# A change to a kernel

A Trainium2 kernel in raw Bass for eight cores. Each change is traced through the code before it is run; then its result is given, and at the end why.

## The inputs

From the reference program:

~~~python
kernel_name = 'mk_flamingo_gated_d1_seqx_r8_214b67'
~~~

The reference program's inputs, by name, type and shape, before any split over the cores:

~~~text
x: float32 [32, 64, 256]
ctx_2048: float32 [32, 64, 256]
g_xattn: float32 [1]
g_ffn: float32 [1]
L0_xattn_Wq: float32 [512, 64]
L0_xattn_Wkv: float32 [1024, 64]
L0_xattn_Wout: float32 [64, 512]
L0_xattn_bout: float32 [64]
L0_ffn_gate_w: float32 [8, 256]
L0_ffn_w1: float32 [8, 128, 256]
L0_ffn_w2: float32 [8, 256, 128]
L0_ffn_w3: float32 [8, 128, 256]
L0_ffn_ws1: float32 [128, 256]
L0_ffn_ws2: float32 [256, 128]
L0_ffn_ws3: float32 [128, 256]
~~~

## The kernel

This version passes the check below. Parts that the changes do not touch are left out, as marked.

~~~python
from contextlib import ExitStack
import numpy as np
import concourse.bass as bass
from concourse import mybir
F32 = mybir.dt.float32
F32R = mybir.dt.float32r
ALU = mybir.AluOpType
ACT = mybir.ActivationFunctionType
AX = mybir.AxisListType
CORES = 8
P = 128
B_ALL, C, N = 32, 64, 256
B = B_ALL // CORES
HEADS, DH = 8, 64
E_ROUTED, INTER = 8, 128
EXPERTS = E_ROUTED + 1
D = N
PAIRS = B // 2
TOK = B * C
JB = N // P
DB = D // P
EPS = 1e-5
LAG = 2
SECONDS_AFTER = {4: [0], 5: [1], 6: [2, 3], 7: [4], 8: [5, 6], 9: [7], 10: [8]}
SPLIT_AFTER = {4: [2], 5: [3, 4], 6: [5], 7: [6]}
ADDED_AFTER = {3: [0], 4: [1], 5: [2], 6: [3], 7: [4], 8: [5]}
LATE = EXPERTS - 2
EARLY = 4
BUSY = {"start": 18, "products": 3, "keys": 4, "weights": 0, "values": 0, "tokens": 4}
G_BUFS = LAG + 1
SPLIT_IN = {1: [0], 2: [1], 3: [2], 4: [3], 5: [4, 5], 6: [6], 7: []}
AT_ONCE = 1
W_COLS = 2 * DB * INTER + D
UC = C + 1
K_ID, K_SEL, K_EARLIER = 0, P, P + 2
K_GATE = K_EARLIER + E_ROUTED ** 2
K_BO = K_GATE + 2
K_ROUTE = K_BO + 1
K_COLS = K_ROUTE + DB * E_ROUTED
HALF = HEADS // 2
HALVES, DUOS = 2 * B, 4 * B
LAST = B - 1
TURNS = range(1, HALVES)
MAX_ROWS = C + 2
COLS = 64
GROUPS = [(0, 1, 2), (3, 4, 5), (6, 7)]
LAST_GROUPS = [(0, 1), (2, 3), (4,), (5,), (6,), (7,)]
NG = len(GROUPS)
LAST_BANKS = NG * LAST + len(LAST_GROUPS) - 2
RING_PAIRS = 3
def uses_in(n):
    scores, maxima, keys = -n % RING_PAIRS, (1 - n) % RING_PAIRS, (2 - n) % RING_PAIRS
    other = [("Y", 0, keys)] if n == HALVES - 3 else [("V", n // 2, keys)] if n % 2 == 0 else []
    if n == 1:
        uses = [("S", 2 * n + 3, maxima), ("G", n + 2, keys), ("P", 2 * n + 1, scores), ("M", n + 1, keys), ("S", 2 * n + 4, maxima)]
    else:
        uses = [("P", 2 * n, scores), ("G", n + 2, keys), ("S", 2 * n + 3, maxima), ("M", n + 1, scores if other else keys)]
        uses += [*other, ("S", 2 * n + 4, maxima), ("P", 2 * n + 1, scores)]
    if n == HALVES - 2:
        uses += [("X", 0, maxima)]
    many = {"P": DUOS, "S": 2 * HALVES, "G": HALVES, "V": B, "M": HALVES, "Y": 1, "X": 1}
    return [((use, i), pair) for use, i, pair in uses if i < many[use] and (use, i) not in HEAD]
HEAD = {("G", 0): 0, ("S", 0): 1, ("S", 1): 2, ("G", 1): 0, ("M", 0): 2, ("P", 0): 1, ("V", 0): 2, ("S", 2): 0, ("P", 1): 1,
        ("S", 3): 2, ("G", 2): 0, ("M", 1): 1, ("S", 4): 1, ("P", 2): 2}
PAIRS_USED = [*HEAD.items()] + [use for n in TURNS for use in uses_in(n)]
RING, PAIR_OF = [[used[k] for used in PAIRS_USED] for k in range(2)]
RING_AT = {use: n for n, use in enumerate(RING)}
EARLIER = [max((m for m in range(n) if PAIR_OF[m] == PAIR_OF[n]), default=None) for n in range(len(RING))]
def groups_of(b):
    return GROUPS if b < LAST else LAST_GROUPS
def group_of(b, h):
    grp = [h in heads for heads in groups_of(b)].index(True)
    return groups_of(b)[grp], NG * b + grp
def normed(m):
    return m + 1 if m < NG * LAST else NG * LAST + LAST_GROUPS[m - NG * LAST][-1] + 1
def shape_constants():
    k = np.zeros((P, K_GATE), np.float32)
    k[:, K_ID:K_ID + P] = np.eye(P)
    for p in range(2):
        k[[p, C + p], K_SEL + p] = 1
    k[:, K_EARLIER:K_GATE] = np.tri(E_ROUTED, k=-1).reshape(-1)
    return k
def need(eng, sem, value):
    if value > 0:
        eng.wait_ge(sem, value)
def build(nc, wqk, wvo, small, xc, xres, w_all, out):
    with ExitStack() as stack:
        def sb(name, shape, dt=F32):
            return stack.enter_context(nc.sbuf_tensor(name, shape, dt))
        def sem(name):
            return stack.enter_context(nc.semaphore(name))
# ... lines 92 to 135 left out
        xt = sb("xt", [P, DB, TOK])
        xth = sb("xth", [P, DB, TOK], F32R)
        xtl = sb("xtl", [P, DB, TOK], F32R)
        logit = sb("logit", [P, PAIRS, E_ROUTED])
        top = sb("top", [P, PAIRS])
# ... lines 141 to 153 left out
        ring_banks = stack.enter_context(nc.psum_tensor("ring_banks", [P, RING_PAIRS, 2, 512], F32))
        pa_banks = stack.enter_context(nc.psum_tensor("pa_banks", [P, 2, 512], F32))
        pa = [pa_banks[:, t, :] for t in range(2)]
        phu = [ring_banks[:, 2, 0, :], ring_banks[:, 2, 1, :], ring_banks[:, 0, 1, :], ring_banks[:, 1, 1, :]]
        def gate_of(e):
            return phu[e % len(phu)][:, 0:TOK]
        def up_of(e):
            return phu[(e + (e == EXPERTS - 1)) % len(phu)][:, TOK:2 * TOK]
        def by_tokens(e):
            return phu[e].rearrange("p (t m i) -> p t m i", t=PAIRS, i=INTER)
        def by_pairs(t):
            return t.rearrange("p (t i) -> p t i", t=PAIRS)
        def gate_and_up(e):
            return [by_tokens(e)[:, :, m, :] for m in range(2)] if e < EARLY else [by_pairs(gate_of(e)), by_pairs(up_of(e))]
        py = [pa, [ring_banks[:, q, 0, :] for q in range(2)]]
        def result_of(e, t):
            return (phu[2 + t] if e == LATE else py[t][min(e, LATE) % 2])[:, 0:D]
        mprod = ring_banks[:, 2, :, 0:HEADS // 4 * C].rearrange("p i (k c) -> p i k c", c=C)
        nprod = pa_banks[:, :, 0:HEADS // 2 * C].rearrange("p o (k c) -> p o k c", c=C)
        wvo_in, small_in, x0_in, c0_in, xc1_in, xc_in, xr_in = (sem(f"{n}_in") for n in ("wvo", "small", "x0", "c0", "xc1", "xc", "xr"))
        wqk_in = [sem(f"wqk_in{i}") for i in range(2)]
# ... lines 175 to 196 left out
        cl_done = sem("cl_done")
        ring_filled = sem("ring_filled")
        kh_done = sem("kh_done")
        kl_done = sem("kl_done")
# ... lines 201 to 216 left out
        tn_done = sem("tn_done")
        turn_filled = sem("turn_filled")
        xt_done = sem("xt_done")
        xth_done = sem("xth_done")
        xtl_done = sem("xtl_done")
        lg_done = sem("lg_done")
        hidden_turned = sem("hidden_turned")
# ... lines 224 to 239 left out
        ghi_done = sem("ghi_done")
        glo_done = sem("glo_done")
        glo_late = sem("glo_late")
        comb_done = sem("comb_done")
        y2_filled = [sem(f"y2_filled{t}") for t in range(PAIRS)]
        ys_done = sem("ys_done")
        y2_done = [sem(f"y2_done{t}") for t in range(PAIRS)]
        out_done = sem("out_done")
        def rows_of(g):
            return slice(C * g, C * g + C)
        def ring_of(use, i):
            return ring_banks[:, PAIR_OF[RING_AT[use, i]], :, :]
        def filled(eng, use, i):
            eng.wait_ge(ring_filled, RING_AT[use, i] + 1)
        def turned_rows(t):
            return (ring_of("X", t) if t < PAIRS - 1 else pa_banks)[:, 0:DB, 0:P]
        def by_duos(t):
            return t[:, :, :].rearrange("r (i p g) c -> r p i (g c)", p=2, g=2)
        def by_halves(t):
            return t.rearrange("r p (i g) c -> r p i (g c)", g=2)
        def w1_of(w, m, db):
            return w[:, (m * DB + db) * INTER:(m * DB + db + 1) * INTER]
        def w13_of(w, db):
            return w[:, 0:2 * DB * INTER].rearrange("p (m d i) -> p d m i", m=2, i=INTER)[:, db, :, :]
        def split_of(e):
            return (glo_early, e + 1) if e < EARLY else (glo_done, e - EARLY + 1) if e < LATE else (glo_late, e - LATE + 1)
        def w2_of(w):
            return w[:, 2 * DB * INTER:]
        def sums_bank(m):
            return ring_banks[:, m - LAST_BANKS, 0, :] if m >= LAST_BANKS else pa[m % 2]
        def group_units(t, heads):
            return t[:, 0:len(heads) * JB * UC].rearrange("p (k c) -> p k c", c=UC)
        def sums_of(t):
            return ring_banks[:, 0, 0, 0:N] if t == PAIRS - 1 else ring_of("Y", t)[:, 0, 0:N]
        def logits_of(t):
            return ring_banks[:, 1, 0, E_ROUTED * t:E_ROUTED * (t + 1)]
        ZEROS = 2 + 2
        block = stack.enter_context(nc.Block())
# ... lines 278 to 298 left out
        def _(pe):
            def keep_busy(times, banks):
                for _ in range(times):
                    pe.matmul(banks[0:1, 0, 0:N], zeros[:, :], zeros[:, :].broadcast_to([P, N]), start=True, stop=True)
            def key_projections(i):
                pe.wait_ge(wqk_in[i], 16)
                for k in range(2 * i, 2 * i + 2):
                    for odd in range(2):
                        rows = rows_of(odd)
                        mm = pe.matmul(mprod[rows, i, k - 2 * i, :], wqk_s[rows, k, 0:C], wqk_s[rows, k, C:2 * C], start=True, stop=True)
                mm.then_inc(mprod_done, 1)
            def value_projections():
                pe.wait_ge(wvo_in, 16)
                for k in range(HEADS // 2):
                    for to in range(2):
                        for odd in range(2):
                            rows = rows_of(odd)
                            mm = pe.matmul(nprod[rows_of(to), odd, k, :], wvo_s[rows, k, 0:C], wvo_s[rows, k, C:2 * C], start=True, stop=True)
                mm.then_inc(nprod_done, 1)
            order = iter(RING)
            def ring(use, i):
                if (use, i) not in RING_AT:
                    return
                assert next(order) == (use, i)
                turn = RING_AT[use, i]
                if EARLIER[turn] is not None:
                    last, j = RING[EARLIER[turn]]
                    pe.wait_ge(*{"P": (exp_done, j + 1), "S": (max_done, j + 1), "G": (kl_done, j + 1), "V": (u_done, j + 1),
                                 "M": (mi_done, j + 1), "Y": (res_done, j + 1), "X": (xt_done, j + 1)}[last])
                product = {"P": duo_scores, "S": hi_scores, "G": keys, "V": values, "M": max_rows, "Y": turn_sums, "X": turn_tokens}[use]
                product(ring_of(use, i), i).then_inc(ring_filled, 1)
            def keys(banks, m):
                b, i = divmod(m, 2)
                if m == 0:
# ... lines 333 to 344 left out
            def values(banks, b):
                if b == 0:
                    keep_busy(BUSY["weights"], banks)
                    pe.wait_ge(nl_done, 1)
                pe.wait_ge(cl_done, b + 1)
                for step, (rows_t, w) in enumerate(((ch, nh), (ch, nl), (cl, nh))):
                    for jb in range(JB):
                        rows = rows_of(jb)
                        mm = pe.matmul(banks[:, jb, :], rows_t[b][rows, P * jb:P * jb + P], w[rows, :, :].rearrange("r h c -> r (h c)"),
                                       start=(step == 0), stop=(step == 2))
                return mm
            def hi_scores(banks, s):
                m, ib = divmod(s, JB)
                b = m // 2
                if s == 0:
                    keep_busy(BUSY["keys"], banks)
                pe.wait_ge(kh_done, m + 1)
                pe.wait_ge(xh_done, b + 1)
# ... lines 363 to 368 left out
            def max_rows(banks, m):
                if m == 0:
                    keep_busy(BUSY["values"], banks)
                pe.wait_ge(max_done, JB * (m + 1))
                if m == 0:
                    pe.wait_ge(consts_done, 1)
                    pe.wait_ge(zero_done, ZEROS)
                for ib in range(JB):
                    for s in range(2):
                        rows = rows_of(s)
                        mm = pe.matmul(banks[0:MAX_ROWS, s, C * ib:C * ib + C], nmax[m % 2][rows, ib, 0:MAX_ROWS], ident_r[rows, C * s:C * s + C], start=True, stop=True)
                return mm
            def duo_products(banks, d):
                m, p = divmod(d, 2)
                b = m // 2
                pe.wait_ge(kl_done, m + 1)
                pe.wait_ge(xl_done, b + 1)
                for step, (w, moving) in enumerate(((kh, xh), (kl, xh), (kh, xl))):
                    for jb in range(JB):
                        for g in range(2):
                            rows = rows_of(g)
                            pe.matmul(banks[:, g, N * jb:N * jb + N], w[m % 3][rows, p, P * jb:P * jb + P], moving[b][rows, :],
                                      start=(step == 0 and jb == 0), stop=False)
            def duo_scores(banks, d):
                m, p = divmod(d, 2)
                if d not in (0, 2):
                    duo_products(banks, d)
                pe.wait_ge(mi_done, m + 1)
                if d == 0:
                    pe.wait_ge(sel_done, 1)
                for g in range(2):
                    rows = rows_of(g)
                    mm = pe.matmul(banks[:, g, :].rearrange("j (b i) -> j b i", i=N), sel[rows, p, :],
                                   mx[m % 2][rows, :].unsqueeze(1).broadcast_to([C, JB, N]), start=False, stop=True)
                return mm
            def weighted(d):
                if not 0 <= d < DUOS:
                    return
                b, k = divmod(d, 4)
                pe.wait_ge(exp_done, d + 1)
                if k == 0:
                    pe.wait_ge(u_done, b + 1)
                for g in range(2):
                    h = 2 * k + g
                    heads, m = group_of(b, h)
                    if h == heads[0] and 2 <= m < LAST_BANKS:
                        pe.wait_ge(norm_done, normed(m - 2))
                    units = group_units(sums_bank(m), heads)
                    for ib in range(JB):
                        for jb in range(JB):
                            for q in range(0, P, COLS):
                                mm = pe.matmul(units[q:q + COLS, JB * heads.index(h) + ib, :], ex[d % 4][:, g, jb, P * ib + q:P * ib + q + COLS], u[b % 2][:, jb, h, :],
                                               start=(jb == 0), stop=(jb == JB - 1))
                    mm.then_inc(av_filled, 1)
            def turn_sums(banks, t):
                pe.wait_ge(acc_done[0], t + 1)
                pe.wait_ge(*((norm_done, NG * LAST + HEADS) if t == PAIRS - 1 else (acc_done[1], t + 1)))
                for ib in range(JB):
                    mm = pe.transpose(sums_of(t)[:, P * ib:P * ib + P], acc[t][:, ib, :, :].rearrange("p b c -> p (b c)"), kst[:, K_ID:K_ID + P])
                return mm
            def turn_tokens(banks, t):
                for db in range(DB):
                    pe.wait_ge(tn_done, DB * t + db + 1)
                    mm = pe.transpose(turned_rows(t)[:, db, :], tn[:, t, P * db:P * db + P], kst[:, K_ID:K_ID + P])
                    if db < DB - 1:
                        mm.then_inc(turn_filled, 1)
                return mm
            def route(t):
                pe.wait_ge(xt_done, t + 1)
                for db in range(DB):
                    gate_t = kst[:, K_ROUTE + E_ROUTED * db:K_ROUTE + E_ROUTED * (db + 1)]
                    mm = pe.matmul(logits_of(t), xt[:, db, P * t:P * t + P], gate_t, start=(db == 0), stop=(db == DB - 1))
                return mm
            def hidden_by_tokens(e, t):
                cols, products = slice(P * t, P * t + P), by_tokens(e)[:, t, :, :]
                pe.wait_ge(wl_done, e + 1)
                for db in range(DB):
                    pe.wait_ge(xth_done, DB * t + db + 1)
                    pe.matmul(products, xth[:, db, cols], w13_of(w_hi[e], db), start=(db == 0), stop=False)
                    pe.matmul(products, xth[:, db, cols], w13_of(w_lo[e], db), start=False, stop=False)
                for db in range(DB):
                    pe.wait_ge(xtl_done, DB * t + db + 1)
                    mm = pe.matmul(products, xtl[:, db, cols], w13_of(w_hi[e], db), start=False, stop=(db == DB - 1))
                return mm
            def turn_hidden(e):
                pe.wait_ge(g_done, e + 1)
                for t in range(PAIRS):
                    mm = pe.transpose(phu[e][:, P * t:P * t + P], g[e % G_BUFS][:, P * t:P * t + P], kst[:, K_ID:K_ID + P])
                mm.then_inc(hidden_turned, 1)
            def first(e):
                pe.wait_ge(wl_done, e + 1)
                if e - len(phu) in range(EARLY):
                    pe.wait_ge(glo_early, e - len(phu) + 1)
                else:
                    need(pe, g_done, e - len(phu) + 1 + (e == EXPERTS - 1))
                for m, bank_ in enumerate((gate_of(e), up_of(e))):
                    for db in range(DB):
                        pe.matmul(bank_, w1_of(w_hi[e], m, db), xth[:, db, :], start=(db == 0), stop=False)
                        pe.matmul(bank_, w1_of(w_lo[e], m, db), xth[:, db, :], start=False, stop=False)
                    for db in range(DB):
                        mm = pe.matmul(bank_, w1_of(w_hi[e], m, db), xtl[:, db, :], start=False, stop=(db == DB - 1))
                    if e == EXPERTS - 1 and m == 0:
                        mm.then_inc(gate_filled, 1)
                mm.then_inc(hu_filled, 1)
            pe.wait_ge(nothing_done, 1)
            keep_busy(BUSY["start"], ring_of("G", 0))
            for i in range(2):
                key_projections(i)
            ring("G", 0)
            ring("S", 0)
            ring("S", 1)
            ring("G", 1)
            value_projections()
            pe.wait_ge(max_done, 1)
            duo_products(ring_of("P", 0), 0)
            ring("M", 0)
            ring("P", 0)
            ring("V", 0)
            ring("S", 2)
            ring("P", 1)
            ring("S", 3)
            ring("G", 2)
            weighted(0)
            ring("M", 1)
            pe.wait_ge(max_done, 4)
            duo_products(ring_of("P", 2), 2)
            ring("S", 4)
            ring("P", 2)
            for n in TURNS:
                if n > 1:
                    ring("P", 2 * n)
                if n == 1:
                    ring("S", 2 * n + 3)
                    weighted(1)
                    ring("G", n + 2)
                    ring("P", 2 * n + 1)
                    ring("M", n + 1)
                    ring("S", 2 * n + 4)
                    continue
                ring("G", n + 2)
                ring("S", 2 * n + 3)
                weighted(2 * n - 2)
                weighted(2 * n - 1)
                ring("M", n + 1)
                if n == HALVES - 3:
                    ring("Y", 0)
                if n % 2 == 0:
                    ring("V", n // 2)
                ring("S", 2 * n + 4)
                ring("P", 2 * n + 1)
                if n == HALVES - 2:
                    ring("X", 0)
            weighted(DUOS - 2)
            weighted(DUOS - 1)
            hidden_by_tokens(0, 0)
            turn_sums(None, PAIRS - 1).then_inc(ring_filled, 1)
            for e in range(1, EARLY):
                hidden_by_tokens(e, 0)
            route(0)
            keep_busy(BUSY["tokens"], pa_banks)
            turn_tokens(None, PAIRS - 1).then_inc(ring_filled, 1)
            def second(e):
                pe.wait_ge(*split_of(e))
                if e == 0:
                    pe.wait_ge(lg_done, 1)
                for t in range(PAIRS):
                    if e != LATE:
                        need(pe, (y2_done[0], ys_done)[t], min(e, LATE) - 1)
                    rows, y = slice(P * t, P * t + P), result_of(e, t)
                    pe.matmul(y, gh[e % G_BUFS][:, rows], w2_of(w_hi[e]), start=True, stop=False)
                    pe.matmul(y, gh[e % G_BUFS][:, rows], w2_of(w_lo[e]), start=False, stop=False)
                    mm = pe.matmul(y, gl[e % G_BUFS][:, rows], w2_of(w_hi[e]), start=False, stop=True)
                    mm.then_inc(y2_filled[t], 1)
            for e in range(EARLY):
                hidden_by_tokens(e, PAIRS - 1).then_inc(hu_filled, 1)
                if e == 0:
                    route(PAIRS - 1).then_inc(ring_filled, 1)
                if e >= LAG:
                    turn_hidden(e - LAG)
# ... lines 548 to 555 left out
        def _(act):
            def context_high(b):
                act.wait_ge(*((c0_in, 16) if b == 0 else (xc1_in, 16) if b == 1 else (xc_in, 16)))
                act.activation(ch[b][:, :], xc_s[:, b, 1, :], ACT.Copy).then_inc(ch_done, 1)
            def key_weights_high(i):
                act.wait_ge(mprod_done, i + 1)
                act.activation(mh[:, 2 * i:2 * i + 2, :], mprod[:, i, :, :], ACT.Copy).then_inc(mh_done, 1)
            def value_weights_high():
                act.wait_ge(nprod_done, 1)
                act.activation(by_duos(nh), by_halves(nprod), ACT.Copy).then_inc(nh_done, 1)
            def keys_high(m):
                if not 0 <= m < HALVES:
                    return
                filled(act, "G", m)
                act.activation(kh[m % 3][:, :, :], ring_of("G", m)[:, :, 0:N], ACT.Copy).then_inc(kh_done, 1)
            def max_in(m):
                if not 0 <= m < HALVES:
                    return
                filled(act, "M", m)
                if m < 2:
                    act.wait_ge(mz_done, m + 1)
                act.activation(mx[m % 2][0:MAX_ROWS, :].rearrange("r (b s i) -> r b s i", s=2, i=C),
                               ring_of("M", m)[0:MAX_ROWS, :, 0:JB * C].rearrange("r s (b i) -> r b s i", i=C), ACT.Copy).then_inc(mi_done, 1)
            def expo(d):
                if not 0 <= d < DUOS:
                    return
                filled(act, "P", d)
                need(act, av_filled, 2 * (d - 4) + 2)
                act.activation(ex[d % 4][:, :, :, :].rearrange("j g b i -> j g (b i)"), ring_of("P", d), ACT.Exp).then_inc(exp_done, 1)
            def values_out(b):
                if b >= B:
                    return
                filled(act, "V", b)
                need(act, av_filled, HEADS * (b - 1))
                act.activation(u[b % 2][:, :, :, 0:C], ring_of("V", b).rearrange("p b (h c) -> p b h c", c=C), ACT.Copy).then_inc(u_done, 1)
            def weights_high(e):
                act.wait_ge(w_in[e], 16)
                act.activation(w_hi[e][:, :], w_raw[e][:, :], ACT.Copy).then_inc(wh_done, 1)
            def turned_high(t):
                for db in range(DB):
                    if db < DB - 1:
                        act.wait_ge(turn_filled, (DB - 1) * t + db + 1)
                    elif t < PAIRS - 1:
                        filled(act, "X", t)
                    else:
                        act.wait_ge(ring_filled, len(RING) + 2)
                    act.activation(xth[:, db, P * t:P * t + P], turned_rows(t)[:, db, :], ACT.Copy).then_inc(xth_done, 1)
            def turned(t):
                act.wait_ge(xtl_done, DB * (t + 1))
                act.activation(xt[:, :, P * t:P * t + P], turned_rows(t), ACT.Copy).then_inc(xt_done, 1)
            act.dma_start(xc_s[:, 0, 0, :], xc[:, 0, 0, :]).then_inc(x0_in, 16)
            act.dma_start(xc_s[:, 0, 1, :], xc[:, 0, 1, :]).then_inc(c0_in, 16)
            key_weights_high(0)
            context_high(0)
            key_weights_high(1)
            keys_high(0)
            act.wait_ge(small_in, 16)
            act.activation(sel[:, :, :], kst[:, K_SEL:K_SEL + 2].unsqueeze(2).broadcast_to([P, 2, P]), ACT.Copy).then_inc(sel_done, 1)
            keys_high(1)
            value_weights_high()
            max_in(0)
            context_high(1)
            expo(0)
            values_out(0)
            expo(1)
            keys_high(2)
            max_in(1)
            act.activation(tg[:, :], kst[:, K_GATE:K_GATE + 2], ACT.Tanh).then_inc(tanh_done, 1)
            for n in TURNS:
                expo(2 * n)
                keys_high(n + 2)
                if n > 1:
                    for e in SPLIT_IN[n]:
                        weights_high(e)
                max_in(n + 1)
                if n % 2 == 0:
                    values_out(n // 2)
                if n % 2 and (n + 3) // 2 < B:
                    context_high((n + 3) // 2)
                expo(2 * n + 1)
                if n == 1:
                    weights_high(0)
                if n == HALVES - 2:
                    turned_high(0)
                    turned(0)
            for e in range(HALVES - 1, EXPERTS):
                weights_high(e)
            turned_high(PAIRS - 1)
            turned(PAIRS - 1)
            def tanh_half(e):
                act.wait_ge(*((hu_filled, e + 1) if e < EXPERTS - 1 else (gate_filled, 1)))
                need(act, hs_done, e - 1)
                act.activation(by_pairs(th[e % 2][:, :]), gate_and_up(e)[0], ACT.Tanh, scale=0.5).then_inc(th_done, 1)
            def hidden_high(e):
                act.wait_ge(*((hidden_turned, e + 1) if e < EARLY else (g_done, e + 1)))
                need(act, y2_filled[1], e - G_BUFS + 1)
                act.activation(gh[e % G_BUFS][:, :], phu[e][:, 0:TOK] if e < EARLY else g[e % G_BUFS][:, :], ACT.Copy).then_inc(ghi_done, 1)
            def result_out(e):
                act.wait_ge(y2_filled[1], e + 1)
                act.wait_ge(comb_done, 1)
                need(act, y2_done[1], e - 1)
                act.activation(ys[e % 2][:, :], result_of(e, 1), ACT.Copy, scale=comb[:, 1, e:e + 1]).then_inc(ys_done, 1)
            for e in range(EARLY):
                tanh_half(e)
# ... lines 660 to 677 left out
        def _(dve):
# ... lines 679 to 682 left out
            def stats(b):
                dve.wait_ge(*((x0_in, 16) if b == 0 else (xc1_in, 16) if b == 1 else (xc_in, 16)))
                dve.bn_stats(bn6[:, b, :], xc_s[:, b, 0, :]).then_inc(bn_done, 1)
            def aggregate(b):
                dve.wait_ge(bn_done, b + 1)
                dve.bn_aggr(mv[:, b, :], bn6[:, b, :]).then_inc(stats_done, 1)
            def norm_high(b):
                dve.wait_ge(rstd_done, min(b + 1, 3))
                dve.tensor_scalar(xh[b][:, :], xc_s[:, b, 0, :], mv[:, b, 0:1], rstd[:, b:b + 1], ALU.subtract, ALU.mult).then_inc(xh_done, 1)
            def norm_full(b):
                dve.tensor_scalar(xn[b][:, :], xc_s[:, b, 0, :], mv[:, b, 0:1], rstd[:, b:b + 1], ALU.subtract, ALU.mult).then_inc(xn_done, 1)
            def key_weights_low(i):
                dve.wait_ge(mh_done, i + 1)
                dve.tensor_tensor(ml[:, 2 * i:2 * i + 2, :], mprod[:, i, :, :], mh[:, 2 * i:2 * i + 2, :].bitcast(F32), ALU.subtract).then_inc(ml_done, 1)
            def value_weights_low():
                dve.wait_ge(nh_done, 1)
                dve.tensor_tensor(by_duos(nl), by_halves(nprod), by_duos(nh).bitcast(F32), ALU.subtract).then_inc(nl_done, 1)
            def keys_low(m):
                if not 0 <= m < HALVES:
                    return
                dve.wait_ge(kh_done, m + 1)
                dve.tensor_tensor(kl[m % 3][:, :, :], ring_of("G", m)[:, :, 0:N], kh[m % 3][:, :, :].bitcast(F32), ALU.subtract).then_inc(kl_done, 1)
            def maxima(s):
                if not 0 <= s < 2 * HALVES:
                    return
                m, ib = divmod(s, JB)
                filled(dve, "S", s)
                columns = nmax[m % 2][:, ib, :].rearrange("i (g c) -> i g c", c=C)[:, :, 0:2]
                dve.tensor_reduce(columns, ring_of("S", s).rearrange("i g (p j) -> i g p j", j=N), AX.X, ALU.max, negate=True).then_inc(max_done, 1)
            def denominators(b, grp):
                heads, m = groups_of(b)[grp], NG * b + grp
                dve.wait_ge(av_filled, HEADS * b + heads[-1] + 1)
                at = JB * heads[0]
                dve.reciprocal(rz[:, b, at:at + JB * len(heads)], group_units(sums_bank(m), heads)[:, :, C]).then_inc(rz_done, 1)
            def divide(b, grp):
                heads, m = GROUPS[grp], NG * b + grp
                dve.wait_ge(rz_done, m + 1)
                need(dve, acc_done[b % 2], b // 2)
                units, at = JB * len(heads), JB * heads[0]
                dve.tensor_tensor(o[b % 2].rearrange("p h b c -> p (h b) c")[:, at:at + units, :], group_units(sums_bank(m), heads)[:, :, 0:C],
                                  rz[:, b, at:at + units].unsqueeze(2).broadcast_to([P, units, C]), ALU.mult).then_inc(norm_done, 1)
            def divide_and_add(grp):
                heads, m = groups_of(LAST)[grp], NG * LAST + grp
                dve.wait_ge(rz_done, m + 1)
                for h in heads:
                    need(dve, norm_done, NG * LAST + h if h > 0 else 0)
                    for ib in range(JB):
                        unit, at = JB * heads.index(h) + ib, JB * h + ib
                        total, part, rest = acc[LAST // 2][:, ib, LAST % 2, :], group_units(sums_bank(m), heads)[:, unit, 0:C], rz[:, LAST, at:at + 1]
                        if h == 0:
                            ins = dve.tensor_scalar(total, part, rest, None, ALU.mult)
                        else:
                            ins = dve.scalar_tensor_tensor(out=total, in0=part, scalar=rest, in1=total, op0=ALU.mult, op1=ALU.add)
                    ins.then_inc(norm_done, 1)
            def normalized(d):
                if not 0 <= d < DUOS:
                    return
                b, k = divmod(d, 4)
                if b < LAST:
                    if k > 0:
                        denominators(b, k - 1)
                        divide(b, k - 1)
                else:
                    for grp, heads in enumerate(LAST_GROUPS):
                        if heads[-1] // 2 == k:
                            denominators(b, grp)
                            divide_and_add(grp)
            def residual(t):
                if t < PAIRS - 1:
                    filled(dve, "Y", t)
                else:
                    dve.wait_ge(ring_filled, len(RING) + 1)
                dve.wait_ge(xr_done, 1)
                dve.scalar_tensor_tensor(out=x1[:, t, :], in0=sums_of(t), scalar=tg[:, 0:1], in1=xr[:, t, :],
                                         op0=ALU.mult, op1=ALU.add).then_inc(res_done, 1)
                dve.wait_ge(res_done, t + 1)
                dve.bn_stats(bn6t[:, t, :], x1[:, t, :]).then_inc(bnt_done, 1)
                dve.wait_ge(bnt_done, t + 1)
                dve.bn_aggr(mvt[:, t, :], bn6t[:, t, :]).then_inc(statt_done, 1)
            def token_norm(t):
                dve.wait_ge(rstdt_done, t + 1)
                for db in range(DB):
                    cols = slice(P * db, P * db + P)
                    dve.tensor_scalar(tn[:, t, cols], x1[:, t, cols], mvt[:, t, 0:1], rstdt[:, t:t + 1], ALU.subtract, ALU.mult).then_inc(tn_done, 1)
            def turned_low(t):
                cols = slice(P * t, P * t + P)
                for db in range(DB):
                    dve.wait_ge(xth_done, DB * t + db + 1)
                    dve.tensor_tensor(xtl[:, db, cols], turned_rows(t)[:, db, :], xth[:, db, cols].bitcast(F32), ALU.subtract).then_inc(xtl_done, 1)
            def logits_out():
                dve.wait_ge(ring_filled, len(RING) + 3)
                dve.tensor_copy(logit[:, :, :].rearrange("p t e -> p (t e)"), ring_banks[:, 1, 0, 0:PAIRS * E_ROUTED]).then_inc(lg_done, 1)
            stats(0)
            aggregate(0)
            key_weights_low(0)
            dve.wait_ge(ch_done, 1)
            dve.tensor_tensor(cl[0][:, :], xc_s[:, 0, 1, :], ch[0][:, :].bitcast(F32), ALU.subtract).then_inc(cl_done, 1)
            key_weights_low(1)
            norm_high(0)
            norm_full(0)
            keys_low(0)
            maxima(0)
            maxima(1)
            value_weights_low()
            keys_low(1)
            stats(1)
            aggregate(1)
            maxima(2)
            norm_high(1)
            maxima(3)
            keys_low(2)
            maxima(4)
            for n in TURNS:
                maxima(2 * n + 3)
                keys_low(n + 2)
                if n == HALVES - 2:
                    token_norm(0)
                if n == 2:
                    norm_high(2)
                    norm_full(2)
                if n > 1:
                    normalized(2 * n - 2)
                normalized(2 * n - 1)
                if n == HALVES - 3:
                    residual(0)
                if n == HALVES - 2:
                    turned_low(0)
                maxima(2 * n + 4)
                if n == 1:
                    for b in range(2, B):
                        stats(b)
                    for b in range(2, B):
                        aggregate(b)
                if n == 3:
                    norm_high(B - 1)
                    norm_full(B - 1)
                if n == 4:
                    dve.wait_ge(tanh_done, 1)
                    dve.tensor_tensor(tgb[:, :], tg[:, 0:1], kst[:, K_BO:K_BO + 1], ALU.mult).then_inc(tg_done, 1)
                    dve.tensor_scalar(hgf[:, :], tg[:, 1:2], 0.5, None, ALU.mult).then_inc(tg_done, 1)
                    dve.wait_ge(tg_done, 2)
                    dve.tensor_copy(comb[:, :, 0], hgf[:, :].broadcast_to([P, PAIRS])).then_inc(tg_done, 1)
            normalized(DUOS - 2)
            normalized(DUOS - 1)
            residual(PAIRS - 1)
            token_norm(PAIRS - 1)
            turned_low(PAIRS - 1)
            def hidden_gate(e):
                dve.wait_ge(th_done, e + 1)
                dve.scalar_tensor_tensor(out=by_pairs(hs[e % 2][:, :]), in0=by_pairs(th[e % 2][:, :]), scalar=1.0, in1=gate_and_up(e)[0],
                                         op0=ALU.add, op1=ALU.mult).then_inc(hs_done, 1)
            def hidden_up(e):
                dve.wait_ge(hs_done, e + 1)
                if e == EXPERTS - 1:
                    dve.wait_ge(hu_filled, e + 1)
                if e >= G_BUFS:
                    dve.wait_ge(*split_of(e - G_BUFS))
                dve.tensor_tensor(by_pairs(g[e % G_BUFS][:, :]), by_pairs(hs[e % 2][:, :]), gate_and_up(e)[1], ALU.mult).then_inc(g_done, 1)
            def hidden_low_early(e):
                dve.wait_ge(ghi_done, e + 1)
                dve.tensor_tensor(gl[e % G_BUFS][:, :], phu[e][:, 0:TOK], gh[e % G_BUFS][:, :].bitcast(F32), ALU.subtract).then_inc(glo_early, 1)
            def add_expert(e, t):
                dve.wait_ge(y2_filled[t], e + 1)
                need(dve, y2_done[t], e)
                dve.scalar_tensor_tensor(out=x1[:, t, :], in0=result_of(e, t), scalar=comb[:, t, e:e + 1], in1=x1[:, t, :],
                                         op0=ALU.mult, op1=ALU.add).then_inc(y2_done[t], 1)
            def over_experts(t):
                return t[:, :].unsqueeze(2).broadcast_to([P, PAIRS, E_ROUTED])
            def hidden_low_late(e):
                dve.wait_ge(ghi_done, e + 1)
                dve.tensor_tensor(gl[e % G_BUFS][:, :], g[e % G_BUFS][:, :], gh[e % G_BUFS][:, :].bitcast(F32), ALU.subtract).then_inc(glo_late, 1)
            hidden_gate(0)
            hidden_up(0)
# ... lines 856 to 862 left out
            dve.wait_ge(top_done, 1)
            dve.tensor_tensor(left[:, :, :], logit[:, :, :], over_experts(top), ALU.subtract).then_inc(left_done, 1)
            dve.tensor_tensor(beats[:, :, :, :], others, own, ALU.is_gt).then_inc(beats_done, 1)
            hidden_gate(1)
# ... lines 867 to 905 left out
        def _(pool):
# ... lines 907 to 912 left out
            def rstd_of(bs, at):
                pool.wait_ge(stats_done, bs.stop)
                pool.tensor_tensor(ve[:, bs], mv[:, bs, 1], eps[:, bs], ALU.add).then_inc(ve_done, 1)
                pool.wait_ge(ve_done, at + 2)
                pool.tensor_tensor(rstd[:, bs], ve[:, bs], minus_half[:, bs], ALU.pow).then_inc(rstd_done, 1)
            def context_low(b):
                pool.wait_ge(ch_done, b + 1)
                pool.tensor_tensor(cl[b][:, :], xc_s[:, b, 1, :], ch[b][:, :].bitcast(F32), ALU.subtract).then_inc(cl_done, 1)
            def x_low(b):
                pool.wait_ge(xn_done, b + 1)
                pool.wait_ge(xh_done, b + 1)
                pool.tensor_tensor(xl[b][:, :], xn[b][:, :], xh[b][:, :].bitcast(F32), ALU.subtract).then_inc(xl_done, 1)
            def weights_low(e):
                pool.wait_ge(wh_done, e + 1)
                pool.tensor_tensor(w_lo[e][:, :], w_raw[e][:, :], w_hi[e][:, :].bitcast(F32), ALU.subtract).then_inc(wl_done, 1)
            def add_first_heads(b):
                pool.wait_ge(norm_done, NG * b + 2)
                s = o[b % 2].rearrange("p h b c -> p h (b c)")
                pool.tensor_tensor(s[:, 0:3, :], s[:, 0:3, :], s[:, 3:6, :], ALU.add).then_inc(add_done, 1)
                pool.wait_ge(add_done, 2 * b + 1)
                pool.tensor_tensor(s[:, 0, :], s[:, 0, :], s[:, 2, :], ALU.add).then_inc(add_done, 1)
            def add_last_heads(b):
                pool.wait_ge(norm_done, NG * (b + 1))
                pool.wait_ge(add_done, 2 * (b + 1))
                pool.tensor_tensor(o[b % 2][:, 0:2, :, :], o[b % 2][:, 0:2, :, :], o[b % 2][:, HEADS - 2:HEADS, :, :], ALU.add).then_inc(two_done, 1)
                pool.wait_ge(two_done, b + 1)
                pool.tensor_tensor(acc[b // 2][:, :, b % 2, :], o[b % 2][:, 0, :, :], o[b % 2][:, 1, :, :], ALU.add).then_inc(acc_done[b % 2], 1)
            def residual_x():
                pool.wait_ge(xr_in, 16)
                pool.wait_ge(tg_done, 1)
                pool.tensor_tensor(xr[:, :, :].rearrange("p t d -> p (t d)"), xr[:, :, :].rearrange("p t d -> p (t d)"),
                                   tgb[:, :].broadcast_to([P, PAIRS * D]), ALU.add).then_inc(xr_done, 1)
            def token_rstd(t):
                pool.wait_ge(statt_done, t + 1)
                pool.tensor_tensor(vet[:, t:t + 1], mvt[:, t, 1:2], eps[:, 0:1], ALU.add).then_inc(vet_done, 1)
                pool.wait_ge(vet_done, t + 1)
                pool.tensor_tensor(rstdt[:, t:t + 1], vet[:, t:t + 1], minus_half[:, 0:1], ALU.pow).then_inc(rstdt_done, 1)
# ... lines 950 to 952 left out
            x_low(0)
            context_low(1)
            rstd_of(slice(1, 2), 2)
            pool.wait_ge(rstd_done, 2)
            pool.tensor_scalar(xn[1][:, :], xc_s[:, 1, 0, :], mv[:, 1, 0:1], rstd[:, 1:2], ALU.subtract, ALU.mult).then_inc(xn_done, 1)
            x_low(1)
            for n in TURNS:
                if n == 5:
                    residual_x()
                if n % 2 and (n + 3) // 2 < B:
                    context_low((n + 3) // 2)
                if n % 2 == 0 and n // 2 + 1 < B:
                    x_low(n // 2 + 1)
                if n == 1:
                    rstd_of(slice(2, B), 3)
                for e in SPLIT_IN[n][:1]:
                    weights_low(e)
                if n % 2 == 0:
                    add_first_heads(n // 2 - 1)
                    add_last_heads(n // 2 - 1)
                if n == HALVES - 3:
                    token_rstd(0)
                for e in SPLIT_IN[n][1:]:
                    weights_low(e)
            weights_low(LATE)
            weights_low(EXPERTS - 1)
            token_rstd(PAIRS - 1)
            def hidden_low(e):
                pool.wait_ge(ghi_done, e + 1)
                need(pool, y2_filled[1], e - G_BUFS + 1)
                pool.tensor_tensor(gl[e % G_BUFS][:, :], g[e % G_BUFS][:, :], gh[e % G_BUFS][:, :].bitcast(F32), ALU.subtract).then_inc(glo_done, 1)
            def add_result(e):
                pool.wait_ge(ys_done, e + 1)
                need(pool, y2_done[1], e)
                pool.tensor_tensor(x1[:, 1, :], x1[:, 1, :], ys[e % 2][:, :], ALU.add).then_inc(y2_done[1], 1)
            for e in range(EARLY, EXPERTS - 1):
                add_result(e - EARLY)
                if e < LATE:
                    hidden_low(e)
            for e in range(EXPERTS - 1 - EARLY, EXPERTS - 1):
                add_result(e)
def kernel(**inputs):
    from concourse import bacc
    from concourse.bass_utils import run_bass_kernel_spmd
    def get(name):
        return np.ascontiguousarray(inputs[name])
    def by_pairs(w):
        return w.reshape(HEADS // 2, P, C).transpose(1, 0, 2)
# ... lines 1001 to 1009 left out
    shared = {
        "wqk": np.concatenate([wk, by_pairs(wq)], axis=2), "wvo": np.concatenate([wv, wo_t], axis=2),
        "small": np.concatenate([shape_constants(), np.tile(gates, (P, 1)), np.concatenate([bout, bout])[:, None], gate_t], axis=1),
# ... lines 1013 to 1015 left out
    def of_core(core):
        xs, cs = (t[B * core:B * core + B].transpose(1, 0, 2) for t in (x, ctx))
        rows = np.stack([xs, cs], axis=2)
        tokens = x[B * core:B * core + B].reshape(PAIRS, P, N).transpose(1, 0, 2)
        own = {"xc": np.concatenate([rows, rows]), "xres": tokens}
        return {f"in_{k}": np.ascontiguousarray(a) for k, a in (shared | own).items()}
# ... lines 1022 to 1024 left out
    args = [nc.dram_tensor(f"in_{k}", arrays[0][f"in_{k}"].shape, F32, kind="ExternalInput").ap() for k in names]
    out = nc.dram_tensor("out", (P, PAIRS, N), F32, kind="ExternalOutput").ap()
# ... lines 1027 to 1030 left out
~~~

## The check

Each version is built for the chip and then run in the instruction-level simulator with its race detector on. The run must end, and the outputs must be finite and agree with the reference within bounds. A version can fail by a data race, a semaphore race, a deadlock, NaN or inf, wrong values, a read of memory that it has not written, or a refusal by the build. The simulator fills memory that was never written with NaN and refuses most reads of bytes that still belong to an earlier tile.

## Change 1, to the kernel above

~~~diff
--- before.py
+++ after.py
@@ -50,14 +50,14 @@
 RING_PAIRS = 3
 def uses_in(n):
     scores, maxima, keys = -n % RING_PAIRS, (1 - n) % RING_PAIRS, (2 - n) % RING_PAIRS
-    other = [("Y", 0, keys)] if n == HALVES - 3 else [("V", n // 2, keys)] if n % 2 == 0 else []
+    other = [("V", (n + 1) // 2, keys)] if n % 2 else [("Y", 0, keys)] if n == HALVES - 2 else []
     if n == 1:
-        uses = [("S", 2 * n + 3, maxima), ("G", n + 2, keys), ("P", 2 * n + 1, scores), ("M", n + 1, keys), ("S", 2 * n + 4, maxima)]
+        uses = [("S", 2 * n + 3, maxima), ("G", n + 2, keys), ("P", 2 * n + 1, scores), *other, ("S", 2 * n + 4, maxima), ("M", n + 1, scores)]
+    elif n == HALVES - 1:
+        uses = [("P", 2 * n, scores), ("X", 0, maxima), ("P", 2 * n + 1, scores)]
     else:
         uses = [("P", 2 * n, scores), ("G", n + 2, keys), ("S", 2 * n + 3, maxima), ("M", n + 1, scores if other else keys)]
         uses += [*other, ("S", 2 * n + 4, maxima), ("P", 2 * n + 1, scores)]
-    if n == HALVES - 2:
-        uses += [("X", 0, maxima)]
     many = {"P": DUOS, "S": 2 * HALVES, "G": HALVES, "V": B, "M": HALVES, "Y": 1, "X": 1}
     return [((use, i), pair) for use, i, pair in uses if i < many[use] and (use, i) not in HEAD]
 HEAD = {("G", 0): 0, ("S", 0): 1, ("S", 1): 2, ("G", 1): 0, ("M", 0): 2, ("P", 0): 1, ("V", 0): 2, ("S", 2): 0, ("P", 1): 1,
@@ -252,7 +252,7 @@
         def filled(eng, use, i):
             eng.wait_ge(ring_filled, RING_AT[use, i] + 1)
         def turned_rows(t):
-            return (ring_of("X", t) if t < PAIRS - 1 else pa_banks)[:, 0:DB, 0:P]
+            return ring_banks[:, 0, 1, 0:D].rearrange("p (d i) -> p d i", i=P) if t < PAIRS - 1 else pa_banks[:, 0:DB, 0:P]
         def by_duos(t):
             return t[:, :, :].rearrange("r (i p g) c -> r p i (g c)", p=2, g=2)
         def by_halves(t):
@@ -442,6 +442,8 @@
             def hidden_by_tokens(e, t):
                 cols, products = slice(P * t, P * t + P), by_tokens(e)[:, t, :, :]
                 pe.wait_ge(wl_done, e + 1)
+                if e == 2 and t < PAIRS - 1:
+                    pe.wait_ge(xt_done, 1)
                 for db in range(DB):
                     pe.wait_ge(xth_done, DB * t + db + 1)
                     pe.matmul(products, xth[:, db, cols], w13_of(w_hi[e], db), start=(db == 0), stop=False)
@@ -502,22 +504,25 @@
                     weighted(1)
                     ring("G", n + 2)
                     ring("P", 2 * n + 1)
+                    ring("V", 1)
+                    ring("S", 2 * n + 4)
+                    weighted(2)
                     ring("M", n + 1)
-                    ring("S", 2 * n + 4)
                     continue
                 ring("G", n + 2)
                 ring("S", 2 * n + 3)
-                weighted(2 * n - 2)
                 weighted(2 * n - 1)
+                if n < HALVES - 1:
+                    weighted(2 * n)
                 ring("M", n + 1)
-                if n == HALVES - 3:
+                if n % 2:
+                    ring("V", (n + 1) // 2)
+                if n == HALVES - 2:
                     ring("Y", 0)
-                if n % 2 == 0:
-                    ring("V", n // 2)
+                if n == HALVES - 1:
+                    ring("X", 0)
                 ring("S", 2 * n + 4)
                 ring("P", 2 * n + 1)
-                if n == HALVES - 2:
-                    ring("X", 0)
             weighted(DUOS - 2)
             weighted(DUOS - 1)
             hidden_by_tokens(0, 0)
@@ -624,20 +629,23 @@
             for n in TURNS:
                 expo(2 * n)
                 keys_high(n + 2)
-                if n > 1:
-                    for e in SPLIT_IN[n]:
-                        weights_high(e)
-                max_in(n + 1)
-                if n % 2 == 0:
-                    values_out(n // 2)
                 if n % 2 and (n + 3) // 2 < B:
                     context_high((n + 3) // 2)
+                if n == 1:
+                    expo(2 * n + 1)
+                    values_out(1)
+                    max_in(n + 1)
+                    weights_high(0)
+                    continue
+                for e in SPLIT_IN[n]:
+                    weights_high(e)
+                max_in(n + 1)
+                if n % 2:
+                    values_out((n + 1) // 2)
+                if n == HALVES - 1:
+                    turned_high(0)
                 expo(2 * n + 1)
-                if n == 1:
-                    weights_high(0)
-                if n == HALVES - 2:
-                    turned_high(0)
-                    turned(0)
+            turned(0)
             for e in range(HALVES - 1, EXPERTS):
                 weights_high(e)
             turned_high(PAIRS - 1)
@@ -795,24 +803,28 @@
             for n in TURNS:
                 maxima(2 * n + 3)
                 keys_low(n + 2)
-                if n == HALVES - 2:
-                    token_norm(0)
-                if n == 2:
-                    norm_high(2)
-                    norm_full(2)
-                if n > 1:
-                    normalized(2 * n - 2)
-                normalized(2 * n - 1)
-                if n == HALVES - 3:
-                    residual(0)
-                if n == HALVES - 2:
-                    turned_low(0)
-                maxima(2 * n + 4)
                 if n == 1:
+                    normalized(1)
+                    maxima(2 * n + 4)
+                    normalized(2)
                     for b in range(2, B):
                         stats(b)
                     for b in range(2, B):
                         aggregate(b)
+                    continue
+                if n == 2:
+                    norm_high(2)
+                    norm_full(2)
+                if n == HALVES - 1:
+                    token_norm(0)
+                normalized(2 * n - 1)
+                if n == HALVES - 2:
+                    residual(0)
+                if n < HALVES - 1:
+                    normalized(2 * n)
+                if n == HALVES - 1:
+                    turned_low(0)
+                maxima(2 * n + 4)
                 if n == 3:
                     norm_high(B - 1)
                     norm_full(B - 1)
@@ -965,15 +977,15 @@
                     x_low(n // 2 + 1)
                 if n == 1:
                     rstd_of(slice(2, B), 3)
-                for e in SPLIT_IN[n][:1]:
+                if n == HALVES - 2:
+                    add_last_heads(n // 2 - 1)
+                    token_rstd(0)
+                for e in SPLIT_IN[n]:
                     weights_low(e)
-                if n % 2 == 0:
-                    add_first_heads(n // 2 - 1)
+                if n % 2 and n < HALVES - 1:
+                    add_first_heads(n // 2)
+                if n % 2 == 0 and n < HALVES - 2:
                     add_last_heads(n // 2 - 1)
-                if n == HALVES - 3:
-                    token_rstd(0)
-                for e in SPLIT_IN[n][1:]:
-                    weights_low(e)
             weights_low(LATE)
             weights_low(EXPERTS - 1)
             token_rstd(PAIRS - 1)
~~~

### Trace

**Step 1. Hunks in order.**
- `uses_in`: V moves to odd turns, Y to turn 6, X to turn 7; the pairs of M and V change (`RING`, `EARLIER`).
- `turned_rows(0)`: formerly columns 0:P of two banks of X's pair; now columns 0:256 of the single bank `ring_banks[:, 0, 1]`.
- `hidden_by_tokens`: a wait on `xt_done` for e=2, t=0.
- PE loop: `weighted` runs one duo earlier, V/Y/X move.
- ACT loop: new order; `turned_high(0)` in turn 7, `turned(0)` after the loop.
- DVE loop: `normalized`, `residual(0)`, `token_norm(0)`, `turned_low(0)` move.
- Pool loop: `add_first_heads` on odd turns, `add_last_heads` on even turns, `token_rstd(0)` in turn 6.

**Step 2. Does the PE order match RING?** With HALVES=8, (scores, maxima, keys) is (2,0,1) for n=1, (1,2,0) for n=2, (0,1,2) for n=3.
- n=1: S5@0, G3@1, P3@2, V1@1, S6@0, M2@2. PE issues S5, w1, G3, P3, V1, S6, w2, M2.
- n=2: P4@1, G4@0, S7@2, M3@0, S8@2, P5@1.
- n=3: P6@0, G5@2, S9@1, M4@0, V2@2, S10@1, P7@0.
- n=4: P8@2, G6@1, S11@0, M5@1, S12@0, P9@2.
- n=5: P10@1, G7@0, S13@2, M6@1, V3@0, S14@2, P11@1.
- n=6: P12@0, S15@1, M7@0, Y0@2, P13@0.
- n=7: P14@2, X0@0, P15@2; G9, V4, M8, S17 and S18 are skipped by `if (use, i) not in RING_AT`.
The assert holds throughout.

**Step 3. Can the ring deadlock in turn 1?** M2 on pair 2 follows P3, so it waits for `exp_done` 4. ACT runs `expo(2)`, `keys_high(3)`, `context_high(2)`, `expo(3)`, `values_out(1)`, `max_in(2)`: expo(3) precedes max_in(2). V1 follows G3 on pair 1 and waits for `kl_done` 4, which DVE gives after `maxima(5)`. M2 also wants `max_done` 6, given by maxima(5). w2 wants `exp_done` 3. All of these are reached.

**Step 4. Are buffers reused too early?** `values_out(2)` needs `av_filled` 8, met by w3 in turn 2; `values_out(3)` needs 16, met by w7 in turn 4, while V3 comes in turn 5. w4 wants `u_done` 2 (V1, turn 1), w8 wants 3 (V2, turn 3), w12 wants 4 (V3, turn 5). `expo(6)` needs 6, met by w2. kh[1] is overwritten by G4 after P3, kh[2] by G5 after P5. nmax[0] is rewritten for S8 after M2, and mx[0] for M4 after P5. No early reuse is found.

**Step 5. Are the sum banks free?** w3 starts m=2 and waits for `norm_done` 1, given by `normalized(1)`. w4 starts m=3 and waits for 2, given by `normalized(2)` in turn 1. w5 starts m=4 and waits for 3, given by `normalized(3)` in DVE turn 2. For m=13 and 14, w15 writes bank 0 of pairs 0 and 1. Pair 0 was last used there by P13, and X0 waited for `exp_done` 14. Pair 1 was last read by maxima(15), covered by M7's `max_done` 16. X0 sits in bank 1 of pair 0, so w15 does not touch it. The body of `divide_and_add` is printed here and its order is unchanged.

**Step 6. Pool's order.** `add_first_heads(0)` waits for `norm_done` 2 in turn 1, given by normalized(2). `add_last_heads(0)` wants 3 in turn 2; `add_first_heads(1)` wants 5, given in turn 3. In turn 6 `add_last_heads(2)` wants 9, from normalized(11), which precedes `residual(0)` on DVE. Then `token_rstd(0)` wants `statt_done` 1 from residual(0). Y0's `acc_done[1]` 1 came in Pool turn 4, and `xr_done` in turn 5. DVE's `token_norm(0)` in turn 7 then gets `rstdt_done` 1. This chain ends.

**Step 7. Does phu[2] overwrite X0's rows?** phu[2] is `ring_banks[:, 0, 1, :]`, the bank of X0. The added `pe.wait_ge(xt_done, 1)` waits for `turned(0)`, which waits for `xtl_done` 2, and that follows both `xth_done` increments. All readers are finished before e=2 starts. For e=0 and e=1 pair 2 is free, since w15 waited for `exp_done` 16. The hazard is covered.

**Step 8. What happens inside X0, now that both halves share a bank?** `turn_tokens(banks, 0)` runs two transposes:
- db=0: waits for `tn_done` 1, writes bank (0,1) columns 0:128, then `mm.then_inc(turn_filled, 1)`.
- db=1: waits only for `tn_done` 2, writes bank (0,1) columns 128:256, then increments `ring_filled`.

ACT's `turned_high(0)` for db=0 does `act.wait_ge(turn_filled, 1)` and at once reads `turned_rows(0)[:, 0, :]`, bank (0,1), all partitions. Does anything order that read against the second transpose? PE has no wait on `xth_done` there, and ACT does not wait for `ring_filled` until db=1. `tn_done` 2 comes from DVE's second `tensor_scalar`, which waits for no ACT read of these rows. So a PE write and an ACT read of one bank and the same quadrants are unordered. The columns are disjoint, but the Trainium skill's PSUM page states that two engines in one bank × quadrant collide whatever the columns, and that the guard must be by bank.

Before the change, db selected `[:, 0:DB, 0:P]`, that is, bank 0 for db=0 and bank 1 for db=1, so the early `turn_filled` release was legitimate.

**Step 9. Is there a second such pair?** DVE's `turned_low(0)` for db=0 waits for `xth_done` 1 and reads bank (0,1); ACT's db=1 copy waits for `ring_filled` and reads the same bank. Nothing orders these either. The skill counts read against read by two engines as a collision. DVE's db=0 read may also meet PE's db=1 write. For t=1 `pa_banks[:, 0:DB, 0:P]` still uses two banks, so that side is untouched.

**Step 10. Are transposed shapes legal?** `ring_banks[:, 0, 1, 0:D]` with D=256 splits into [P, 2, 128], and each output is [128, 128] fp32 within a bank. The full read by `turned` has matching shape with `xt[:, :, 0:128]`. The form is accepted.

**Step 11. Weighing.** Ring order, buffer reuse and waits all close. What remains is step 8: in turn 7 PE writes the second half of a bank while ACT is released to read its first half, with no ordering edge in either direction, and step 9 adds an ACT/DVE pair. The missing edge exists on every schedule. The numerical values would be right if no collision were modelled, so the failure to expect is the race report on a PSUM bank.

Verdict before the run: it fails with a data race (chance of passing: 10 in 100).

### Result

The version failed with a data race.

~~~text
PsumBankConflict: PSUM bank conflict (core 0): Activation READ(ring_banks) and the earlier PE WRITE(ring_banks) both use PSUM bank 1, partitions 0-31, and nothing orders them: the earlier instruction is PE instruction #623 and engine Activation is only synchronized with PE instructions through #622.
Prior Instruction I-906 :  PE Matmult wait:S[tn_done]>=2 out=[dt.float32@ring_banks_set+640:[[3072, 128], [1, 128]]] in=[dt.float32@kst_set:[[213, 128], [1, 128]], dt.float32@tn_set+128:[[512, 128], [1, 128]]] start_tensor_calc=True stop_tensor_calc=True is_transpose=True tile_size=(128, 128) tile_position=(0, 0)  update:S[ring_filled]++1
Current Instruction I-1347 : ACT Activation wait:S[turn_filled]>=1 out=[dt.float32r@xth_set:[[512, 128], [1, 128]]] in=[dt.float32@ring_banks_set+512:[[3072, 128], [1, 128]], 0, 1, 0] func=ActivationFunctionType.Copy  update:S[xth_done]++1
~~~

## Trying a fix

Step 8 found this: Activation #I-1347, `turned_high(0)` at `turn_filled` 1, reads bank 1 while PE #623 (I-906, `ring_filled`) writes offset 640 there. The halves need separate banks, outside those of `weighted(15)`; `ring_banks[:, 1, 1]` is free, and that also cures step 9.

~~~diff
--- before.py
+++ after.py
@@ -253,5 +253,5 @@
             eng.wait_ge(ring_filled, RING_AT[use, i] + 1)
         def turned_rows(t):
-            return ring_banks[:, 0, 1, 0:D].rearrange("p (d i) -> p d i", i=P) if t < PAIRS - 1 else pa_banks[:, 0:DB, 0:P]
+            return ring_banks[:, 0:DB, 1, 0:P] if t < PAIRS - 1 else pa_banks[:, 0:DB, 0:P]
         def by_duos(t):
             return t[:, :, :].rearrange("r (i p g) c -> r p i (g c)", p=2, g=2)
~~~

Half 0 stays in bank 1 of pair 0; half 1 moves to bank 1 of pair 1, whose last reader, `maxima(15)`, is covered by M7's wait for `max_done` 16. `weighted(15)` and `route` use bank 0 of these pairs. The new bank is also `phu[3]`, first written for e=3, after the e=2 wait for `xt_done` 1. The remaining risk is a second fault of the reordered turns, hidden so far, or in unprinted lines. Chance of passing: 88 in 100.

The patched version passed the check.

The run confirms that separate banks remove the reported conflict; the patched version was not run on a chip. This cures the fault: the second transpose and the first copy no longer share a bank, and the early release stays. It gives up keeping X0 in one bank of its own ring pair: half 1 now lies in pair 1, whose last reader M7's wait covers, and `EARLIER` does not record that for X0. A wait for X0's `ring_filled` before the first copy would also order the reported pair and DVE's first read against the second transpose, but alone it would leave the ACT/DVE pair of step 9 in one bank.

## Why change 1 failed

The deciding rule is the PSUM page of the Trainium skill: two engines in one bank and quadrant must be ordered, whatever the columns. Before change 1, `[:, 0:DB, 0:P]` put the halves in two banks, which protected the early release. The page measured `PSUM_COLLISION`, status 1004 and wrong read data when such accesses overlap, so a chip would be harmed where these overlap (not run).

The trace in hindsight. The verdict before the run was right, and step 8 decided it: it named the second transpose and ACT's early copy. The failing run confirms its missing edge. It does not test step 9, whose ACT/DVE and DVE/PE pairs the check did not reach. By the code those stood in the failing version, and the patched version lacks them because the halves lie in different banks. Steps 2 to 7 hold for the ring order, the exp and kl waits and the norm counts, and the pass agrees with them. The `xt_done` guard of step 7 now covers `phu[3]` as well, since e=3 is issued after e=2.

To carry over. When a change packs data that lay in two PSUM banks into one, recheck each semaphore that released a reader after only part of the writes, and each pair of engines reading the parts: the guard must cover the whole bank and quadrant, even for disjoint columns.
